# A change to a kernel

A Trainium2 kernel in Tile for eight cores. Each change is traced through the code before it is run; then its result is given, and at the end why.

## The inputs

From the reference program:

~~~python
kernel_name = 'mk_perceiver_d1_seqx_r2_924c67'
~~~

The reference program's inputs, by name, type and shape, before any split over the cores:

~~~text
x: bfloat16 [16, 128, 512]
ctx_1024: bfloat16 [16, 2048, 512]
L0_xattn_wq: bfloat16 [512, 512]
L0_xattn_bq: bfloat16 [512]
L0_xattn_wk: bfloat16 [512, 512]
L0_xattn_bk: bfloat16 [512]
L0_xattn_wv: bfloat16 [512, 512]
L0_xattn_bv: bfloat16 [512]
L0_xattn_wo: bfloat16 [512, 512]
L0_xattn_bo: bfloat16 [512]
L0_attn_ln1_scale: bfloat16 [512]
L0_attn_ln1_bias: bfloat16 [512]
L0_attn_wq: bfloat16 [512, 16, 32]
L0_attn_wk: bfloat16 [512, 16, 32]
L0_attn_wv: bfloat16 [512, 16, 32]
L0_attn_wo: bfloat16 [16, 32, 512]
L0_attn_ln2_scale: bfloat16 [512]
L0_attn_ln2_bias: bfloat16 [512]
L0_attn_w1: bfloat16 [512, 2048]
L0_attn_b1: bfloat16 [2048]
L0_attn_w2: bfloat16 [2048, 512]
L0_attn_b2: bfloat16 [512]
L0_ffn_w_gate: bfloat16 [1408, 512]
L0_ffn_w_up: bfloat16 [1408, 512]
L0_ffn_w_down: bfloat16 [512, 1408]
~~~

## The kernel

This version passes the check below. Lines that stand in the diff are not repeated here, as marked.

~~~python
import concourse.bass as bass
import concourse.tile as tile
from concourse import mybir
F32 = mybir.dt.float32
BF = mybir.dt.bfloat16
# ... lines 6 to 11 stand in the diff
S = 2048
SCALE = 1.0 / (32.0 ** 0.5)
C6 = (1.0 / 6.0) * (1.0 + 2.0 ** -22)
def input_shard_spec():
    return {
        "x": (ALLC, None, None),
        "ctx_1024": (ALLC, None, None),
        "L0_ffn_w_gate": (ALLC, None),
        "L0_ffn_w_up": (ALLC, None),
        "L0_ffn_w_down": (ALLC, None),
    }
def kernel(tc, ins, outs):
    nc = tc.nc
    out = outs[0]
    V, A, P, T, SY = nc.vector, nc.scalar, nc.gpsimd, nc.tensor, nc.sync
    from contextlib import ExitStack
    with ExitStack() as st:
        sb = st.enter_context(tc.sbuf_pool(name="sb", bufs=1))
        sb2 = st.enter_context(tc.sbuf_pool(name="sb2", bufs=2))
        sbc = st.enter_context(tc.sbuf_pool(name="sbc", bufs=8))
        ps_s = st.enter_context(tc.psum_pool(name="ps_s", bufs=1))
        ps_o = st.enter_context(tc.psum_pool(name="ps_o", bufs=2))
# ... lines 34 to 80 stand in the diff
        dsh = wsh[0:64, 2048:3456]
# ... lines 82 to 100 stand in the diff
            SY.dma_start(out=t[:], in_=ins["L0_attn_w1"][:, c * 512:(c + 1) * 512].rearrange("(k p) n -> p k n", p=128))
            w1.append(t)
        for c in range(4):
            t = sbc.tile([128, 4, 512], BF, name="ctxraw")
# ... lines 105 to 113 stand in the diff
        def ln_stats(src, tag):
            st6 = sb2.tile([128, 6], F32, name="st6")
            V.bn_stats(st6[:], src)
            mv = sb2.tile([128, 2], F32, name="mv")
            V.bn_aggr(mv[:], st6[:])
            return mv
        def rstd_of(mv, specs, tag):
            n = len(specs)
            ve = sb2.tile([128, n], F32, name="ve")
            for i, (m, a) in enumerate(specs):
                V.tensor_scalar(out=ve[:, i:i + 1], in0=mv[:, 1:2], scalar1=m, scalar2=a, op0=ALU.mult, op1=ALU.add)
# ... lines 125 to 135 stand in the diff
            am = sb2.tile([npart, nb], F32, name="q_am")
            V.tensor_reduce(out=am[:], in_=s3, axis=AX.X, op=ALU.max, apply_absolute_value=True)
            sc = sb2.tile([npart, nb], F32, name="q_sc")
            V.tensor_scalar(out=sc[:], in0=am[:], scalar1=C6, scalar2=1e-12, op0=ALU.mult, op1=ALU.max)
            inv = sb2.tile([npart, nb], F32, name="q_inv")
            V.reciprocal(inv[:], sc[:])
            bc = lambda t: t[:].unsqueeze(2).broadcast_to([npart, nb, 16])
            return s3, bc(sc), bc(inv)
        def quant(src, npart, n, dst, a, m):
            s3, sc, inv = quant_scale(src, npart, n)
            a3 = a.rearrange("p (b k) -> p b k", k=16)
            V.tensor_tensor(out=a3, in0=s3, in1=inv, op=ALU.mult)
            A.activation(out=m, in_=a, func=AF.Abs, scale=4194304.0)
            V.scalar_tensor_tensor(out=a, in0=m, scalar=6291456.0, in1=a, op0=ALU.max, op1=ALU.add)
            V.scalar_tensor_tensor(out=a, in0=m, scalar=6291456.0, in1=a, op0=ALU.max, op1=ALU.subtract)
            V.scalar_tensor_tensor(out=dst.rearrange("p (b k) -> p b k", k=16), in0=a3, scalar=-1.0,
                                   in1=sc, op0=ALU.mult, op1=ALU.mult)
        def quant_pool(src, npart, n, dst, a, m):
            s3, sc, inv = quant_scale(src, npart, n)
            a3 = a.rearrange("p (b k) -> p b k", k=16)
            P.tensor_tensor(out=a3, in0=s3, in1=inv, op=ALU.mult)
            A.activation(out=m, in_=a, func=AF.Abs, scale=4194304.0)
            P.tensor_scalar(out=m, in0=m, scalar1=6291456.0, scalar2=None, op0=ALU.max)
# ... lines 159 to 222 stand in the diff
            for bk in range(2):
                o4 = O[bk][:, 0:264].rearrange("p (s d) -> p s d", d=33)
                rl = sb2.tile([128, 8], F32, name="rl")
                V.reciprocal(rl[:], o4[:, :, 32])
                for rr in range(2):
                    V.tensor_tensor(out=d5[:, bk * 2 + rr], in0=o4[:, rr * 4:rr * 4 + 4, 0:32],
                                    in1=rl[:, rr * 4:rr * 4 + 4].unsqueeze(2).broadcast_to([128, 4, 32]), op=ALU.mult)
        wmine = sb.tile([128, 2112], BF, name="wmine")
        wall = sb.tile([128, 8, 2112], BF, name="wall")
# ... lines 232 to 293 stand in the diff
                pq = wt([128, 4, 128])
                for g in range(4):
                    for k in range(4):
                        T.matmul(pq[:, g, :], lhsT=w[:, k, g * 128:(g + 1) * 128], rhs=zT[:, k, :], start=(k == 0), stop=(k == 3))
# ... lines 298 to 320 stand in the diff
                    slot = rr * 4 + g
                    T.matmul(O[slot // 8][:, (slot % 8) * 33:(slot % 8) * 33 + 33], lhsT=am[:, rr, g, :], rhs=va[:, 4 * g + rr, :],
                             start=True, stop=True, skip_group_check=True)
            at = sbt.tile([128, 512], BF, name="ao_")
            heads_out(O, at[:])
# ... lines 326 to 350 stand in the diff
                pm = wt([128, 4, 128])
                for mi in range(4):
                    for k in range(4):
# ... lines 354 to 371 stand in the diff
            V.tensor_scalar(out=x3[:], in0=x2[:], scalar1=mv[:, 0:1], scalar2=r[:, 0:1], op0=ALU.subtract, op1=ALU.mult)
# ... lines 373 to 438 stand in the diff
~~~

## The check

Each version is built for the chip and then run in the instruction-level simulator with its race detector on. The run must end, and the outputs must be finite and agree with the reference within bounds. A version can fail by a data race, a semaphore race, a deadlock, NaN or inf, wrong values, a read of memory that it has not written, or a refusal by the build. The simulator fills memory that was never written with NaN and refuses most reads of bytes that still belong to an earlier tile. Tile gives a tile its slot at its first write; tiles of one tag take their slots in the order in which the code first writes them, while other ready work may be reordered; a deadlock over slots is found when the kernel is built. The race detector takes semaphore waits and drains, with what follows from them, as order. Queue order serves between TensorE's matmuls and transposes, except in the row-tile case below; on another engine it does not order a compute instruction's write after an earlier compute instruction's read, whatever the distance. It also counts as data races, when nothing orders them, two engines on one PSUM bank and 32-partition quadrant, reads included; two matmuls from different row tiles of one tiling mode into one bank and quadrant; and two Pool instructions in which different Q7 cores both read or both write the same 16 partitions, the cores being counted from each operand's start partition. A wait on an engine's compute instruction covers its earlier compute instructions. Most reads of SBUF or PSUM bytes last written under another tensor's name are refused, padding included.

## Change 1, to the kernel above

~~~diff
--- before.py
+++ after.py
@@ -6,6 +6,7 @@
 ALU = mybir.AluOpType
 AF = mybir.ActivationFunctionType
 AX = mybir.AxisListType
+ET = mybir.EngineType
 ALLC = ("core_a", "core_b", "hbm")
 GROUPS = [list(range(8))]
 NB = 2
@@ -34,47 +35,53 @@
         ps_w = st.enter_context(tc.psum_pool(name="ps_w", bufs=2))
         att = ExitStack()
         sb3 = att.enter_context(tc.sbuf_pool(name="sb3", bufs=2))
-        tp = [st.enter_context(tc.sbuf_pool(name="tpA", bufs=1)), None] if False else [None, None]
+        sb4 = att.enter_context(tc.sbuf_pool(name="sb4", bufs=1))
+        tp = [None, None]
+        ms = st.enter_context(tc.manual_schedule(engines={ET.PE, ET.Activation, ET.DVE, ET.Pool}))
         ident = sb.tile([128, 128], BF, name="ident")
-        V.memset(ident[:], 1.0)
+        P.memset(ident[:], 1.0)
         P.affine_select(out=ident[:], in_=ident[:], compare_op=ALU.is_equal, fill=0.0, base=0,
                         pattern=[[-1, 128]], channel_multiplier=1)
-        mask = sb.tile([128, 128], BF, name="mask")
-        V.memset(mask[:], 1.0)
-        P.affine_select(out=mask[:], in_=mask[:], compare_op=ALU.is_ge, fill=0.0, base=0,
+        mhalf = sb.tile([128, 2], F32, name="mhalf")
+        P.memset(mhalf[:], -0.5)
+        nmask = sb.tile([128, 128], BF, name="nmask")
+        P.memset(nmask[:], 0.0)
+        P.affine_select(out=nmask[:], in_=nmask[:], compare_op=ALU.is_ge, fill=-1e30, base=0,
                         pattern=[[1, 128]], channel_multiplier=-1)
-        mhalf = sb.tile([128, 2], F32, name="mhalf")
-        V.memset(mhalf[:], -0.5)
+        VVt = [sb4.tile([128, 4, 16, 33], BF, name=f"VV{i}") for i in range(2)]
+        for t in VVt:
+            P.memset(t[:, :, :, 32:33], 1.0)
         xs = sb.tile([128, NB, 512], BF, name="xs")
-        ctx_raw = [[], []]
-        def load_ctx(b, c, split=1):
-            src = ins["ctx_1024"][b, :, :].rearrange("(p n) h -> p n h", n=16)
+        ctx_raw = []
+        def load_ctx(n, split=1):
+            src = ins["ctx_1024"][n // 4, :, :].rearrange("(p n) h -> p n h", n=16)
             t = sbc.tile([128, 4, 512], BF, name="ctxraw")
             w = 4 // split
+            c = n % 4
             for i in range(split):
                 SY.dma_start(out=t[:, i * w:(i + 1) * w, :], in_=src[:, c * 4 + i * w:c * 4 + (i + 1) * w, :])
-            ctx_raw[b].append(t)
-        def load_w(key, kt, n, eng, rr=None):
-            t = sb.tile([128, kt, n], BF, name=dict(L0_attn_wo="w_L0_xattn_wq").get(key, "w_" + key))
+            ctx_raw.append(t)
+        def load_w(key, rr=None):
+            t = sb.tile([128, 4, 512], BF, name=dict(L0_attn_wo="w_L0_xattn_wq").get(key, "w_" + key))
             ap = ins[key]
             flat = ap.rearrange(rr) if rr else ap
-            eng.dma_start(out=t[:], in_=flat.rearrange("(k p) n -> p k n", p=128))
+            SY.dma_start(out=t[:], in_=flat.rearrange("(k p) n -> p k n", p=128))
             return t
-        load_ctx(0, 0, 2)
+        A.dma_start(out=xs[:], in_=ins["x"][:, :, :].rearrange("b p h -> p b h"))
+        load_ctx(0, 2)
         rows = sb.tile([44, 128], BF, name="rows")
         r0 = 0
         OFF = {}
-        A.dma_start(out=xs[:], in_=ins["x"][:, :, :].rearrange("b p h -> p b h"))
         for key, nr in [("L0_xattn_bq", 4), ("L0_xattn_bk", 4), ("L0_xattn_bv", 4), ("L0_attn_ln1_scale", 4),
                         ("L0_attn_ln1_bias", 4), ("L0_attn_ln2_scale", 4), ("L0_attn_ln2_bias", 4), ("L0_attn_b1", 16)]:
-            (A if r0 < 12 else P).dma_start(out=rows[r0:r0 + nr, :], in_=ins[key][:].rearrange("(g p) -> g p", p=128))
+            A.dma_start(out=rows[r0:r0 + nr, :], in_=ins[key][:].rearrange("(g p) -> g p", p=128))
             OFF[key] = r0
             r0 += nr
-        wk = load_w("L0_xattn_wk", 4, 512, SY)
-        wv = load_w("L0_xattn_wv", 4, 512, SY)
-        wq = load_w("L0_xattn_wq", 4, 512, SY)
-        for c in range(1, 4):
-            load_ctx(0, c)
+        wk = load_w("L0_xattn_wk")
+        wq = load_w("L0_xattn_wq")
+        wv = load_w("L0_xattn_wv")
+        for n in range(1, 4):
+            load_ctx(n)
         wsh = sb.tile([128, 4096], BF, name="gat")
         gsh = wsh[0:88, 0:1024].rearrange("p (j h) -> p j h", j=2)
         ush = wsh[0:88, 1024:2048].rearrange("p (j h) -> p j h", j=2)
@@ -82,19 +89,19 @@
         SY.dma_start(out=gsh, in_=ins["L0_ffn_w_gate"][:, :].rearrange("(p j) h -> p j h", j=2))
         SY.dma_start(out=ush, in_=ins["L0_ffn_w_up"][:, :].rearrange("(p j) h -> p j h", j=2))
         SY.dma_start(out=dsh, in_=ins["L0_ffn_w_down"][:, :])
-        load_ctx(1, 0)
-        wo = load_w("L0_xattn_wo", 4, 512, SY)
+        load_ctx(4)
+        load_ctx(5)
+        wo = load_w("L0_xattn_wo")
         bo_b = sb.tile([128, 512], BF, name="bo_b")
         SY.dma_start(out=bo_b[:], in_=ins["L0_xattn_bo"][:].unsqueeze(0).broadcast_to([128, 512]))
-        load_ctx(1, 1)
         b2_b = sb.tile([128, 512], BF, name="b2_b")
         SY.dma_start(out=b2_b[:], in_=ins["L0_attn_b2"][:].unsqueeze(0).broadcast_to([128, 512]))
-        aq = load_w("L0_attn_wq", 4, 512, SY, "d h m -> d (h m)")
-        ak = load_w("L0_attn_wk", 4, 512, SY, "d h m -> d (h m)")
-        av = load_w("L0_attn_wv", 4, 512, SY, "d h m -> d (h m)")
-        load_ctx(1, 2)
-        ao = load_w("L0_attn_wo", 4, 512, SY, "h m d -> (h m) d")
-        load_ctx(1, 3)
+        aq = load_w("L0_attn_wq", "d h m -> d (h m)")
+        ak = load_w("L0_attn_wk", "d h m -> d (h m)")
+        av = load_w("L0_attn_wv", "d h m -> d (h m)")
+        load_ctx(6)
+        load_ctx(7)
+        ao = load_w("L0_attn_wo", "h m d -> (h m) d")
         w1, w2 = [], []
         for c in range(4):
             t = sbc.tile([128, 4, 512], BF, name="ctxraw")
@@ -105,9 +112,6 @@
             SY.dma_start(out=t[:], in_=ins["L0_attn_w2"][c * 512:(c + 1) * 512, :].rearrange("(k p) n -> p k n", p=128))
             w2.append(t)
         cols = sb.tile([128, 44], F32, name="cols")
-        pt = ps_w.tile([128, 44], BF, name="pw")
-        T.transpose(pt[:], rows[:], ident[0:44, 0:44])
-        V.tensor_copy(cols[:], pt[:])
         def col(key, i):
             o = OFF[key] + i
             return cols[:, o:o + 1]
@@ -125,11 +129,6 @@
             r = sb2.tile([128, n], F32, name="rstd")
             P.tensor_tensor(out=r[:], in0=ve[:], in1=mhalf[:, 0:n], op=ALU.pow)
             return r
-        def transpose4(src, n=4):
-            p = ps_w.tile([128, n, 128], BF, name="pw")
-            for i in range(n):
-                T.transpose(p[:, i, :], src[:, i * 128:(i + 1) * 128], ident[:])
-            return p
         def quant_scale(src, npart, n):
             nb = n // 16
             s3 = src.rearrange("p (b k) -> p b k", k=16)
@@ -159,64 +158,85 @@
             P.tensor_tensor(out=a, in0=a, in1=m, op=ALU.add)
             P.tensor_tensor(out=a, in0=a, in1=m, op=ALU.subtract)
             P.tensor_tensor(out=dst.rearrange("p (b k) -> p b k", k=16), in0=a3, in1=sc, op=ALU.mult)
-        QT = []
-        for b in range(NB):
+        QT, xnTs, xns = [None, None], [None, None], [None, None]
+        def q_ln(b):
             mv = ln_stats(xs[:, b, :], "q")
             r = rstd_of(mv, [(1.0, 1e-5)], "q")
-            xn = sb2.tile([128, 512], BF, name="xn")
+            xn = xns[b] = sb2.tile([128, 512], BF, name="xn")
             V.tensor_scalar(out=xn[:], in0=xs[:, b, :], scalar1=mv[:, 0:1], scalar2=r[:, 0:1], op0=ALU.subtract, op1=ALU.mult)
-            p = transpose4(xn[:])
-            xnT = sb2.tile([128, 4, 128], BF, name="xnT")
-            V.tensor_copy(xnT[:], p[:])
+        def q_tr(b):
+            p = ps_w.tile([128, 4, 128], BF, name="pw")
+            for i in range(4):
+                T.transpose(p[:, i, :], xns[b][:, i * 128:(i + 1) * 128], ident[:])
+            xnTs[b] = sb2.tile([128, 4, 128], BF, name="xnT")
+            V.tensor_copy(xnTs[b][:], p[:])
+        def q_mm(b):
             pq = ps_w.tile([128, 4, 128], F32, name="pw")
             for g in range(4):
                 for k in range(4):
-                    T.matmul(pq[:, g, :], lhsT=wq[:, k, g * 128:(g + 1) * 128], rhs=xnT[:, k, :], start=(k == 0), stop=(k == 3))
-            qt = sb.tile([128, 4, 128], BF, name=f"QT{b}")
+                    T.matmul(pq[:, g, :], lhsT=wq[:, k, g * 128:(g + 1) * 128], rhs=xnTs[b][:, k, :], start=(k == 0), stop=(k == 3))
+            QT[b] = sb.tile([128, 4, 128], BF, name=f"QT{b}")
             for g in range(4):
-                V.tensor_scalar(out=qt[:, g, :], in0=pq[:, g, :], scalar1=col("L0_xattn_bq", g), scalar2=None, op0=ALU.add)
-            QT.append(qt)
-        x1s = [None, None]
-        KTs, VVs, Os = [None, None], [None, None], [None, None]
-        def proj_chunk(b, c):
-            KT = KTs[b] = sb3.tile([128, 4, 512], BF, name="KT")
-            VV = VVs[b] = sb3.tile([128, 4, 16, 33], BF, name="VV")
-            P.memset(VV[:, :, :, 32:33], 1.0)
-            ctxT = sb3.tile([128, 4, 512], BF, name="ctxT")
-            for hp in range(2):
+                V.tensor_scalar(out=QT[b][:, g, :], in0=pq[:, g, :], scalar1=col("L0_xattn_bq", g), scalar2=None, op0=ALU.add)
+        KTs, VVs, cTs, Os = {}, {}, {}, [None, None]
+        def pT(n, hp):
+            def f():
+                if hp == 0:
+                    cTs[n] = sb3.tile([128, 4, 512], BF, name="ctxT")
                 p = ps_w.tile([128, 2, 512], BF, name="pw")
                 for hh in range(2):
                     for j in range(4):
                         T.transpose(p[:, hh, j * 128:(j + 1) * 128],
-                                    ctx_raw[b][c][:, j, (hp * 2 + hh) * 128:(hp * 2 + hh + 1) * 128], ident[:])
-                V.tensor_copy(ctxT[:, hp * 2:hp * 2 + 2, :], p[:])
-            for g in range(4):
+                                    ctx_raw[n][:, j, (hp * 2 + hh) * 128:(hp * 2 + hh + 1) * 128], ident[:])
+                V.tensor_copy(cTs[n][:, hp * 2:hp * 2 + 2, :], p[:])
+            return f
+        def pK(n, g):
+            def f():
+                if g == 0:
+                    KTs[n] = sb3.tile([128, 4, 512], BF, name="KT")
                 p = ps_w.tile([128, 512], F32, name="pw")
                 for k in range(4):
-                    T.matmul(p[:], lhsT=wk[:, k, g * 128:(g + 1) * 128], rhs=ctxT[:, k, :], start=(k == 0), stop=(k == 3))
-                V.tensor_scalar(out=KT[:, g, :], in0=p[:], scalar1=col("L0_xattn_bk", g), scalar2=None, op0=ALU.add)
-            for j in range(4):
+                    T.matmul(p[:], lhsT=wk[:, k, g * 128:(g + 1) * 128], rhs=cTs[n][:, k, :], start=(k == 0), stop=(k == 3))
+                V.tensor_scalar(out=KTs[n][:, g, :], in0=p[:], scalar1=col("L0_xattn_bk", g), scalar2=None, op0=ALU.add)
+            return f
+        def pV(n, j):
+            def f():
+                VVs[n] = VVt[n % 2]
                 p = ps_w.tile([128, 512], F32, name="pw")
                 for k in range(4):
-                    T.matmul(p[:], lhsT=ctxT[:, k, j * 128:(j + 1) * 128], rhs=wv[:, k, :], start=(k == 0), stop=(k == 3))
-                A.copy(VV[:, j, :, 0:32], p[:].rearrange("p (h d) -> p h d", d=32))
-        def attn_kt(b, kt):
-            if kt == 0:
-                Os[b] = [ps_o.tile([128, 512], F32, name="Ob") for _ in range(2)]
-            O, KT, VV = Os[b], KTs[b], VVs[b]
+                    T.matmul(p[:], lhsT=cTs[n][:, k, j * 128:(j + 1) * 128], rhs=wv[:, k, :], start=(k == 0), stop=(k == 3))
+                src = p[:].rearrange("p (h d) -> p h d", d=32)
+                if j % 2 == 0:
+                    V.tensor_copy(VVs[n][:, j, :, 0:32], src)
+                else:
+                    A.copy(VVs[n][:, j, :, 0:32], src)
+            return f
+        def pieces(n):
+            t = [pT(n + 1, 0), pT(n + 1, 1)] if n < 7 else []
+            k = [pK(n, g) for g in range(4)]
+            v = [pV(n, j) for j in range(4)]
+            return k + [v[0]] + t[:1] + v[1:3] + t[1:] + v[3:]
+        def scores(n, j):
+            b = n // 4
             sps = ps_s.tile([128, 4, 512], F32, name="S")
             for g in range(4):
                 for r in range(4):
-                    T.matmul(sps[:, r, g * 128:(g + 1) * 128], lhsT=KT[32 * r:32 * r + 32, g, (kt % 4) * 128:(kt % 4) * 128 + 128],
+                    T.matmul(sps[:, r, g * 128:(g + 1) * 128], lhsT=KTs[n][32 * r:32 * r + 32, g, j * 128:j * 128 + 128],
                              rhs=QT[b][32 * r:32 * r + 32, g, :], start=True, stop=True)
             pr = sb3.tile([128, 4, 4, 128], BF, name="Pr")
             A.activation(out=pr[:].rearrange("p r g q -> p r (g q)"), in_=sps[:], func=AF.Exp, scale=SCALE)
+            return pr
+        def pv(n, j, pr):
+            b, kt = n // 4, (n % 4) * 4 + j
+            if kt == 0:
+                Os[b] = [ps_o.tile([128, 512], F32, name="Ob") for _ in range(2)]
+            O = Os[b]
             for r in range(4):
                 for g in range(4):
                     h = 4 * g + r
                     slot = r * 4 + g
                     o = O[slot // 8][:, (slot % 8) * 33:(slot % 8) * 33 + 33]
-                    T.matmul(o, lhsT=pr[:, r, g, :], rhs=VV[:, kt % 4, h, :], start=(kt == 0 and slot % 8 == 0), stop=(kt == 15),
+                    T.matmul(o, lhsT=pr[:, r, g, :], rhs=VVs[n][:, j, h, :], start=(kt == 0 and slot % 8 == 0), stop=(kt == 15),
                              skip_group_check=True)
         def heads_out(O, dst):
             d5 = dst.rearrange("p (g r d) -> p r g d", g=4, r=4)
@@ -232,62 +252,96 @@
         def ffn_weights():
             qa = sb.tile([88, 1024], F32, name="qa_w")
             qm = sb.tile([88, 1024], F32, name="qm_w")
+            jobs = [(wsh[0:88, 0:1024], 88, 1024), (wsh[0:88, 1024:2048], 88, 1024),
+                    (wsh[0:64, 2048:2752], 64, 704), (wsh[0:64, 2752:3456], 64, 704)]
+            for i, (qd, npt, n) in enumerate(jobs):
+                yield
+                s3, sc, inv = quant_scale(qd, npt, n)
+                a, m = qa[0:npt, 0:n], qm[0:npt, 0:n]
+                a3 = a.rearrange("p (b k) -> p b k", k=16)
+                P.tensor_tensor(out=a3, in0=s3, in1=inv, op=ALU.mult)
+                yield
+                yield
+                A.activation(out=m, in_=a, func=AF.Abs, scale=4194304.0)
+                P.tensor_scalar(out=m, in0=m, scalar1=6291456.0, scalar2=None, op0=ALU.max)
+                P.tensor_tensor(out=a, in0=a, in1=m, op=ALU.add)
+                P.tensor_tensor(out=a, in0=a, in1=m, op=ALU.subtract)
+                P.tensor_tensor(out=qd.rearrange("p (b k) -> p b k", k=16), in0=a3, in1=sc, op=ALU.mult)
+            yield
             for i in range(2):
                 qd = wsh[0:88, i * 1024:(i + 1) * 1024]
-                quant_pool(qd, 88, 1024, qd, qa[:], qm[:])
                 dst = wmine[:, i * 704:(i + 1) * 704].rearrange("p (k c j) -> p j k c", k=4, j=2)
                 for j in range(2):
                     p = ps_w.tile([128, 4, 88], BF, name="pw")
                     for k in range(4):
                         T.transpose(p[:, k, :], qd[:, j * 512 + k * 128:j * 512 + (k + 1) * 128], ident[0:88, 0:88])
                     V.tensor_copy(dst[:, j], p[:])
-            for i in range(2):
-                qd = wsh[0:64, 2048 + i * 704:2048 + (i + 1) * 704]
-                quant_pool(qd, 64, 704, qd, qa[0:64, 0:704], qm[0:64, 0:704])
+                    yield
+            yield
+            yield
             dst = wmine[:, 1408:2112].rearrange("p (i d) -> p i d", d=64)
             p = ps_w.tile([128, 11, 64], BF, name="pw")
             for i in range(11):
                 T.transpose(p[:, i, :], dsh[:, i * 128:(i + 1) * 128], ident[0:64, 0:64])
             V.tensor_copy(dst, p[:])
+            yield
             with tc.collective(replica_groups=GROUPS, shared_outs=[wall[:]], sems=1) as cc:
                 (recv,) = cc.sems
                 inc = cc.remote_dma_broadcast_einops(wall[:], wmine[:], remote_sem=recv, repeat="R p f -> S p R f")
                 cc.wait_inc(recv, inc, acquire=[wall[:]])
         outs_sb = sb.tile([128, NB, 512], BF, name="outs_sb")
-        gat = [None, None]
+        sbt2 = [None, None]
         def tail(b):
             sbt = tp[b]
-            wt = lambda sh, dt=F32: (ps_w.tile(sh, dt, name="pw") if b == 0 else ps_o.tile(sh, dt, name="Ob"))
+            cnt = [0]
+            def wt(sh, dt=F32):
+                cnt[0] += 1
+                if b == 1 and cnt[0] % 2:
+                    return ps_o.tile(sh, dt, name="Ob")
+                return ps_w.tile(sh, dt, name="pw")
             def tr4(src, n=4):
                 p = wt([128, n, 128], BF)
                 for i in range(n):
                     T.transpose(p[:, i, :], src[:, i * 128:(i + 1) * 128], ident[:])
                 return p
+            def affine4(dst, p, s, o):
+                for k in range(4):
+                    if k % 2 == 0:
+                        V.tensor_scalar(out=dst[:, k, :], in0=p[:, k, :], scalar1=col(s, k), scalar2=col(o, k), op0=ALU.mult, op1=ALU.add)
+                    else:
+                        A.activation(out=dst[:, k, :], in_=p[:, k, :], func=AF.Identity, scale=col(s, k), bias=col(o, k))
             ao_ = sbt.tile([128, 512], BF, name="ao_")
             heads_out(Os[b], ao_[:])
+            xb = sbt.tile([128, 512], F32, name="xb")
+            P.tensor_tensor(out=xb[:], in0=xs[:, b, :], in1=bo_b[:], op=ALU.add)
+            yield
             p = tr4(ao_[:])
             aoT = sbt.tile([128, 4, 128], BF, name="aoT")
             for k in range(4):
-                V.tensor_scalar(out=aoT[:, k, :], in0=p[:, k, :], scalar1=col("L0_xattn_bv", k), scalar2=None, op0=ALU.add)
-            xb = sbt.tile([128, 512], F32, name="xb")
-            P.tensor_tensor(out=xb[:], in0=xs[:, b, :], in1=bo_b[:], op=ALU.add)
+                if k % 2 == 0:
+                    V.tensor_scalar(out=aoT[:, k, :], in0=p[:, k, :], scalar1=col("L0_xattn_bv", k), scalar2=None, op0=ALU.add)
+                else:
+                    A.activation(out=aoT[:, k, :], in_=p[:, k, :], func=AF.Identity, bias=col("L0_xattn_bv", k))
+            yield
             pw = wt([128, 512])
             for k in range(4):
                 T.matmul(pw[:], lhsT=aoT[:, k, :], rhs=wo[:, k, :], start=(k == 0), stop=(k == 3))
             x1 = sbt.tile([128, 512], F32, name="x1")
             V.tensor_tensor(out=x1[:], in0=pw[:], in1=xb[:], op=ALU.add)
-            yield
             mv = ln_stats(x1[:], "l1")
             r = rstd_of(mv, [(1.0, 1e-5), (1.0 + 1e-6, 1e-11)], "l1")
-            y0 = sbt.tile([128, 512], F32, name="y0")
             z = sbt.tile([128, 512], BF, name="z")
             V.tensor_scalar(out=z[:], in0=x1[:], scalar1=mv[:, 0:1], scalar2=r[:, 1:2], op0=ALU.subtract, op1=ALU.mult)
-            V.tensor_scalar(out=y0[:], in0=x1[:], scalar1=mv[:, 0:1], scalar2=r[:, 0:1], op0=ALU.subtract, op1=ALU.mult)
+            y0 = sbt.tile([128, 512], F32, name="y0")
+            P.tensor_scalar(out=y0[:], in0=x1[:], scalar1=mv[:, 0:1], scalar2=r[:, 0:1], op0=ALU.subtract, op1=ALU.mult)
+            base = sbt.tile([128, 512], F32, name="xb")
+            P.tensor_tensor(out=base[:], in0=x1[:], in1=b2_b[:], op=ALU.add)
+            yield
             p = tr4(z[:])
             zT = sbt.tile([128, 4, 128], BF, name="zT")
-            for k in range(4):
-                V.tensor_scalar(out=zT[:, k, :], in0=p[:, k, :], scalar1=col("L0_attn_ln1_scale", k),
-                                scalar2=col("L0_attn_ln1_bias", k), op0=ALU.mult, op1=ALU.add)
+            affine4(zT, p, "L0_attn_ln1_scale", "L0_attn_ln1_bias")
+            va = sbt.tile([128, 16, 33], BF, name="va")
+            P.memset(va[:, :, 32:33], 1.0)
             yield
             qk = []
             for w, nm in ((aq, "fq"), (ak, "fk")):
@@ -298,23 +352,31 @@
                 f = sbt.tile([128, 4, 128], BF, name=nm)
                 V.tensor_scalar(out=f[:], in0=pq[:], scalar1=0.0, scalar2=0.001, op0=ALU.max, op1=ALU.add)
                 qk.append(f)
+                yield
             fq, fk = qk
-            pv = wt([128, 512])
+            pv_ = wt([128, 512])
             for k in range(4):
-                T.matmul(pv[:], lhsT=zT[:, k, :], rhs=av[:, k, :], start=(k == 0), stop=(k == 3))
-            va = sbt.tile([128, 16, 33], BF, name="va")
-            P.memset(va[:, :, 32:33], 1.0)
-            A.copy(va[:, :, 0:32], pv[:].rearrange("p (h d) -> p h d", d=32))
-            yield
-            sps = ps_s.tile([128, 4, 512], F32, name="S")
-            for g in range(4):
-                for rr in range(4):
-                    T.matmul(sps[:, rr, g * 128:(g + 1) * 128], lhsT=fk[32 * rr:32 * rr + 32, g, :],
-                             rhs=fq[32 * rr:32 * rr + 32, g, :], start=True, stop=True)
+                T.matmul(pv_[:], lhsT=zT[:, k, :], rhs=av[:, k, :], start=(k == 0), stop=(k == 3))
+            A.copy(va[:, :, 0:32], pv_[:].rearrange("p (h d) -> p h d", d=32))
+            yield
             am = sbt.tile([128, 4, 4, 128], BF, name="am")
+            if b == 1:
+                sps = ps_s.tile([128, 4, 512], F32, name="S")
             for rr in range(4):
-                V.tensor_tensor(out=am[:, rr], in0=sps[:, rr, :].rearrange("p (g q) -> p g q", g=4),
-                                in1=mask[:].unsqueeze(1).broadcast_to([128, 4, 128]), op=ALU.mult)
+                bank = sps[:, rr, :] if b == 1 else wt([128, 512])[:]
+                T.matmul(bank.rearrange("p (g q) -> p g q", g=4), lhsT=ident[:], rhs=nmask[:].unsqueeze(1).broadcast_to([128, 4, 128]),
+                         start=True, stop=False, skip_group_check=True)
+                for g in range(4):
+                    T.matmul(bank[:, g * 128:(g + 1) * 128], lhsT=fk[32 * rr:32 * rr + 32, g, :],
+                             rhs=fq[32 * rr:32 * rr + 32, g, :], start=False, stop=True, skip_group_check=True)
+                dst = am[:, rr].rearrange("p g q -> p (g q)")
+                if rr % 2 == 0:
+                    V.tensor_scalar(out=dst, in0=bank, scalar1=0.0, scalar2=None, op0=ALU.max)
+                else:
+                    A.activation(out=dst, in_=bank, func=AF.Relu)
+                if rr == 1:
+                    yield
+            yield
             O = [wt([128, 512]) for _ in range(2)]
             for rr in range(4):
                 for g in range(4):
@@ -326,25 +388,24 @@
             yield
             p = tr4(at[:])
             atT = sbt.tile([128, 4, 128], BF, name="aoT")
-            V.tensor_copy(atT[:], p[:])
+            V.tensor_copy(atT[:, 0:2], p[:, 0:2])
+            A.copy(atT[:, 2:4], p[:, 2:4])
+            yield
             pw = wt([128, 512])
             for k in range(4):
                 T.matmul(pw[:], lhsT=atT[:, k, :], rhs=ao[:, k, :], start=(k == 0), stop=(k == 3))
             xa = sbt.tile([128, 512], F32, name="xa")
             V.tensor_tensor(out=xa[:], in0=pw[:], in1=y0[:], op=ALU.add)
-            base = sbt.tile([128, 512], F32, name="xb")
-            P.tensor_tensor(out=base[:], in0=x1[:], in1=b2_b[:], op=ALU.add)
-            P.tensor_tensor(out=base[:], in0=base[:], in1=xa[:], op=ALU.add)
             mv = ln_stats(xa[:], "l2")
             r = rstd_of(mv, [(1.0, 1e-6)], "l2")
             y = sbt.tile([128, 512], BF, name="z")
             V.tensor_scalar(out=y[:], in0=xa[:], scalar1=mv[:, 0:1], scalar2=r[:, 0:1], op0=ALU.subtract, op1=ALU.mult)
+            P.tensor_tensor(out=base[:], in0=base[:], in1=xa[:], op=ALU.add)
             yield
             p = tr4(y[:])
             yT = sbt.tile([128, 4, 128], BF, name="zT")
-            for k in range(4):
-                V.tensor_scalar(out=yT[:, k, :], in0=p[:, k, :], scalar1=col("L0_attn_ln2_scale", k),
-                                scalar2=col("L0_attn_ln2_bias", k), op0=ALU.mult, op1=ALU.add)
+            affine4(yT, p, "L0_attn_ln2_scale", "L0_attn_ln2_bias")
+            yield
             u = sbt.tile([128, 16, 128], BF, name="u")
             o1 = OFF["L0_attn_b1"]
             for mq in range(4):
@@ -354,18 +415,17 @@
                         T.matmul(pm[:, mi, :], lhsT=w1[mq][:, k, mi * 128:(mi + 1) * 128], rhs=yT[:, k, :], start=(k == 0), stop=(k == 3))
                 V.tensor_tensor(out=u[:, mq * 4:mq * 4 + 4, :], in0=pm[:],
                                 in1=cols[:, o1 + mq * 4:o1 + mq * 4 + 4].unsqueeze(2).broadcast_to([128, 4, 128]), op=ALU.add)
+                if b == 1:
+                    A.activation(out=u[:, mq * 4:mq * 4 + 4, :], in_=u[:, mq * 4:mq * 4 + 4, :], func=AF.Gelu_apprx_tanh)
                 yield
             if b == 0:
                 A.activation(out=u[:], in_=u[:], func=AF.Gelu_apprx_tanh)
-            else:
-                for mq in range(4):
-                    A.activation(out=u[:, mq * 4:mq * 4 + 4, :], in_=u[:, mq * 4:mq * 4 + 4, :], func=AF.Gelu_apprx_tanh)
+                yield
             pw = wt([128, 512])
             for m in range(16):
                 T.matmul(pw[:], lhsT=u[:, m, :], rhs=w2[m // 4][:, m % 4, :], start=(m == 0), stop=(m == 15))
             x2 = sbt.tile([128, 512], F32, name="x1")
             V.tensor_tensor(out=x2[:], in0=pw[:], in1=base[:], op=ALU.add)
-            yield "mlp"
             mv = ln_stats(x2[:], "l3")
             r = rstd_of(mv, [(1.0, 1e-5)], "l3")
             x3 = sbt.tile([128, 512], F32, name="xb")
@@ -373,66 +433,130 @@
             xq = sbt.tile([128, 512], BF, name="z")
             qa = sbt.tile([128, 512], F32, name="xa")
             quant(x3[:], 128, 512, xq[:], qa[:], x3[:])
+            yield
             p = tr4(xq[:])
             xqT = sbt.tile([128, 4, 128], BF, name="zT")
-            V.tensor_copy(xqT[:], p[:])
+            V.tensor_copy(xqT[:, 0:2], p[:, 0:2])
+            A.copy(xqT[:, 2:4], p[:, 2:4])
             yield
             hq = sbt.tile([128, 1408], BF, name="hq")
             hqT = sbt.tile([128, 11, 128], BF, name="hqT")
-            done = 0
-            pd = ps_s.tile([128, 4, 512], F32, name="S") if b == 1 else None
-            for rp in range(4):
-                pg = wt([128, 2, 176])
-                pu = wt([128, 2, 176])
+            hs = {}
+            ptile = ps_s.tile([128, 4, 512], F32, name="S") if b == 1 else None
+            def gu_mm(rp):
+                pg = ptile[:, rp, 0:352] if b == 1 else wt([128, 352])[:]
+                pu = wt([128, 352])
                 for k in range(4):
-                    T.matmul(pg[:], lhsT=xqT[:, k, :], rhs=wall[:, 2 * rp:2 * rp + 2, k * 176:(k + 1) * 176], start=(k == 0), stop=(k == 3))
+                    T.matmul(pg.rearrange("p (a c) -> p a c", a=2), lhsT=xqT[:, k, :], rhs=wall[:, 2 * rp:2 * rp + 2, k * 176:(k + 1) * 176], start=(k == 0), stop=(k == 3))
                 for k in range(4):
-                    T.matmul(pu[:], lhsT=xqT[:, k, :], rhs=wall[:, 2 * rp:2 * rp + 2, 704 + k * 176:704 + (k + 1) * 176], start=(k == 0), stop=(k == 3))
-                th = sbt2[b].tile([128, 2, 176], F32, name="th")
-                A.activation(out=th[:], in_=pg[:], func=AF.Tanh, scale=0.5)
-                h = sbt2[b].tile([128, 2, 176], F32, name="h")
-                V.scalar_tensor_tensor(out=h[:], in0=th[:], scalar=1.0, in1=pg[:], op0=ALU.add, op1=ALU.mult)
+                    T.matmul(pu[:].rearrange("p (a c) -> p a c", a=2), lhsT=xqT[:, k, :], rhs=wall[:, 2 * rp:2 * rp + 2, 704 + k * 176:704 + (k + 1) * 176], start=(k == 0), stop=(k == 3))
+                return pg, pu
+            def gu_a(rp, pg, pu):
+                th = sbt2[b].tile([128, 352], F32, name="th")
+                A.activation(out=th[:], in_=pg, func=AF.Tanh, scale=0.5)
+                h = sbt2[b].tile([128, 352], F32, name="h")
+                V.scalar_tensor_tensor(out=h[:], in0=th[:], scalar=1.0, in1=pg, op0=ALU.add, op1=ALU.mult)
                 V.scalar_tensor_tensor(out=h[:], in0=h[:], scalar=0.5, in1=pu[:], op0=ALU.mult, op1=ALU.mult)
-                hf = h[:].rearrange("p a c -> p (a c)")
-                quant(hf, 128, 352, hq[:, rp * 352:(rp + 1) * 352], th[:].rearrange("p a c -> p (a c)"), hf)
-                new = (rp + 1) * 352 // 128
+                s3, sc, inv = quant_scale(h[:], 128, 352)
+                a = th[:]
+                P.tensor_tensor(out=a.rearrange("p (b k) -> p b k", k=16), in0=s3, in1=inv, op=ALU.mult)
+                A.activation(out=h[:], in_=a, func=AF.Abs, scale=4194304.0)
+                hs[rp] = (a, h[:], sc)
+            def gu_b(rp):
+                a, m, sc = hs[rp]
+                V.scalar_tensor_tensor(out=a, in0=m, scalar=6291456.0, in1=a, op0=ALU.max, op1=ALU.add)
+                V.scalar_tensor_tensor(out=a, in0=m, scalar=6291456.0, in1=a, op0=ALU.max, op1=ALU.subtract)
+                V.scalar_tensor_tensor(out=hq[:, rp * 352:(rp + 1) * 352].rearrange("p (b k) -> p b k", k=16),
+                                       in0=a.rearrange("p (b k) -> p b k", k=16), scalar=-1.0, in1=sc, op0=ALU.mult, op1=ALU.mult)
+            def gu_t(rp):
+                done, new = rp * 352 // 128, (rp + 1) * 352 // 128
                 p = tr4(hq[:, done * 128:new * 128], new - done)
-                V.tensor_copy(hqT[:, done:new, :], p[:])
-                done = new
-                yield
+                if b == 0:
+                    V.tensor_copy(hqT[:, done:new, :], p[:])
+                else:
+                    A.copy(hqT[:, done:new, :], p[:])
+            if b == 0:
+                for rp in range(6):
+                    gu = gu_mm(rp) if rp < 4 else None
+                    if 1 <= rp <= 4:
+                        gu_b(rp - 1)
+                    if rp < 4:
+                        gu_a(rp, *gu)
+                    if rp >= 2:
+                        gu_t(rp - 2)
+                    yield
+            else:
+                gus = [gu_mm(rp) for rp in range(4)]
+                for rp in range(6):
+                    if rp < 4:
+                        gu_a(rp, *gus[rp])
+                    if 1 <= rp <= 4:
+                        gu_b(rp - 1)
+                    if rp >= 2:
+                        gu_t(rp - 2)
             pw = wt([128, 512])
             for i in range(11):
                 T.matmul(pw[:], lhsT=hqT[:, i, :], rhs=wall[:, :, 1408 + i * 64:1408 + (i + 1) * 64], start=(i == 0), stop=(i == 10))
             V.tensor_tensor(out=outs_sb[:, b, :], in0=pw[:], in1=x2[:], op=ALU.add)
-            gat[b] = sb.tile([128, 8, 512], BF, name="gat")
-            with tc.collective(replica_groups=GROUPS, shared_outs=[gat[b][:]], sems=1) as cc:
+            yield
+        def gather_out(b):
+            gat = sb.tile([128, 8, 512], BF, name="gat")
+            with tc.collective(replica_groups=GROUPS, shared_outs=[gat[:]], sems=1) as cc:
                 (recv,) = cc.sems
-                inc = cc.remote_dma_broadcast_einops(gat[b][:], outs_sb[:, b, :], remote_sem=recv, repeat="R p f -> S p R f")
-                cc.wait_inc(recv, inc, acquire=[gat[b][:]])
-            SY.dma_start(out=out[:, :, :].rearrange("(r b) p h -> b p r h", b=NB)[b], in_=gat[b][:])
-            yield "end"
-        sbt2 = [None, None]
+                inc = cc.remote_dma_broadcast_einops(gat[:], outs_sb[:, b, :], remote_sem=recv, repeat="R p f -> S p R f")
+                cc.wait_inc(recv, inc, acquire=[gat[:]])
+            SY.dma_start(out=out[:, :, :].rearrange("(r b) p h -> b p r h", b=NB)[b], in_=gat[:])
+        q_ln(0)
+        pt = ps_w.tile([128, 44], BF, name="pw")
+        T.transpose(pt[:], rows[:], ident[0:44, 0:44])
+        V.tensor_copy(cols[:], pt[:])
+        pT(0, 0)()
+        pT(0, 1)()
+        q_tr(0)
+        for g in range(4):
+            pK(0, g)()
+        q_mm(0)
+        q_ln(1)
+        fw = ffn_weights()
         tA = None
-        for b in range(NB):
-            for c in range(4):
-                proj_chunk(b, c)
-                for j in range(4):
-                    attn_kt(b, c * 4 + j)
-                    if tA is not None:
-                        if next(tA) == "mlp":
-                            tA_rest, tA = tA, None
-                if b == 0 and c == 1:
-                    ffn_weights()
-            if b == 0:
+        for n in range(8):
+            if n == 0:
+                todo = [[pV(0, j) for j in range(4)] + [pT(1, 0), pT(1, 1)]]
+                nx = pieces(1)
+                todo += [nx[0:3], nx[3:6], nx[6:]]
+            elif n < 7:
+                nx = pieces(n + 1)
+                todo = [nx[0:2], nx[2:4], nx[4:7], nx[7:]]
+            else:
+                todo = [[], [], [], []]
+            if n == 1:
+                todo[0].append(lambda: q_tr(1))
+                todo[1].append(lambda: q_mm(1))
+            for j in range(4):
+                pr = scores(n, j)
+                if tA is not None:
+                    next(tA, None)
+                for f in todo[j]:
+                    f()
+                if n < 4:
+                    next(fw, None)
+                pv(n, j, pr)
+                if tA is not None:
+                    next(tA, None)
+            if n == 3:
+                for _ in fw:
+                    pass
                 tp[0] = st.enter_context(tc.sbuf_pool(name="tpA", bufs=1, side="right"))
                 sbt2[0] = st.enter_context(tc.sbuf_pool(name="tpA2", bufs=1, side="right"))
                 tA = tail(0)
+                next(tA)
+        for _ in tA:
+            pass
         att.close()
         tp[1] = st.enter_context(tc.sbuf_pool(name="tpB", bufs=1, reuse_waits="tile"))
         sbt2[1] = st.enter_context(tc.sbuf_pool(name="tpB2", bufs=2, reuse_waits="tile"))
         tB = tail(1)
-        tails = [tB, tA_rest]
-        while tails:
-            for t in list(tails):
-                if next(t, "end") == "end":
-                    tails.remove(t)
+        gather_out(0)
+        for _ in tB:
+            pass
+        gather_out(1)
~~~

### Trace

1. Hunks in order.
- `ET` is added.
- A pool `sb4` and `manual_schedule` over PE, Activation, DVE and Pool are added. The memsets move to Pool, `mask` becomes the additive `nmask`, and `VVt` holds two permanent tiles.
- The loads are renumbered 0 to 7 and reordered on SY. All row loads are on ACT.
- The `cols` transpose moves to the later main sequence.
- The Q path splits into `q_ln`, `q_tr`, `q_mm`. The projection becomes `pT`, `pK`, `pV`; attention becomes `scores` and `pv`.
- `ffn_weights` becomes a generator.
- `tail` has more yields, splits reads over V and A, masks through PE, and pipelines the gate/up part.
- `gather_out` and a new driver loop close the kernel.

2. PSUM total. `S` is 4×512 fp32, four banks; `Ob` has two; `pw` has two. That makes eight, the full count, unchanged.

3. Under a written order, can any slot wait form a cycle? An instruction waits only on earlier ones provided each evicted tile has all its accessors written earlier. Tags are taken one at a time.
- `ctxT`, bufs 2: `pieces(n)` holds `pT(n+1, ..)`. Loop 0 runs `pT(1)` in `todo[0]`, after `pV(0,0..3)`; `pieces(1)` then writes cTs[2] over cTs[0], whose last reader `pV(0,3)` is already written. Loop 3 runs `pieces(4)` and writes cTs[5] over cTs[3], whose pieces ran in loop 2. Loop 6 runs `pieces(7)` with `t` empty: eight items, slices 2, 2, 3, 1. None is lost.
- `KT`, bufs 2: loop n writes KT[n+1] over KT[n-1], last read by `scores(n-1,3)`.
- `VVt[n % 2]`: `pV(n+1)` overwrites columns 0:32 after `pv(n-1,3)`. Column 32 keeps its 1.0 from Pool, so all 33 columns are written.
- `Pr`, bufs 2: each is used in its own j step.

4. Do `Ob` tiles collide between batches? `Os[1]` is first written by `pv(4,0)`. `next(tA)` after n=3 runs `heads_out(Os[0], ...)`, so its readers come first. In tail(1), `wt` uses `Ob` on odd counts, and its first use follows `heads_out(Os[1])`. This closes by that order.

5. Can `pw` with two slots jam in tail(0)? Every tile is copied out before the next yield. `O` takes both slots, then `heads_out` reads them before yielding. `gu_mm` takes both, `gu_a` reads both, and only then does `gu_t` ask for one. In tail(1) the four `pu` tiles alternate between pools, two and two, exactly filling them; the first `gu_t` comes after `gu_a(2)`, so a slot is freeable.

6. `th`, `h` and `q_sc`. For b == 0 the pool has bufs 1, but `gu_b(rp - 1)` is written before `gu_a(rp, *gu)`, so one slot serves. For b == 1 the order is a0, a1, b0, a2, b1, t0, with two slots, and a2 follows b0. `q_sc` has two buffers and the same lifetimes. The `ffn_weights` jobs hold `sc` across two yields, but no other `quant_scale` runs before n=3 ends, where `for _ in fw` drains it.

7. `hqT` coverage: rp 0 to 3 gives block ranges 0:2, 2:5, 5:8, 8:11. Blocks 2:5 end at column 640, below 704, so `gu_b(1)` has written them. All eleven are covered.

8. DMA slots. Eight ctx tiles fill `ctxraw`; w1 and w2 follow. `w2[3]` waits for ctx 7, read by `pT(7)` in loop 5, j=2 and j=3. By count of yields the `u` matmuls begin at loop 5, j=2, needing `w1` over ctx 0 to 3, long released. The `w2` matmul is in the 19th segment, loop 6, j=0, after `pT(7)`. `ao` shares the `wq` slot, last read by `q_mm(1)` in loop 1; PE up to there needs only ctx 0 to 2, which SY issues before it. No cycle.

9. The mask. `affine_select` on `nmask` keeps 0 where q − p ≥ 0 and fills −1e30 elsewhere, the old orientation. `lhsT=ident` gives nmask[p,q], since the products 0 × −1e30 are zeros, not NaN. Its `start=True` clears the bank and sets bits on all 512 columns, so the `start=False` products add. This is the rule of the Trainium skill's page on PSUM. −1e30 plus a product stays very negative; max or Relu gives 0. Unmasked sums are positive since `fq` and `fk` are at least 0.001, so Relu changes nothing.

10. Is there a row-tile race there? The identity product uses all 128 rows; `fk` uses rows 32rr to 32rr+31. They are of different tiling modes, and within one bank only one 32-row tile writes. `rr` changes the bank in `S`. With `pw`, a slot is reused only after the reads of the tile that held it. Per the check, queue order serves otherwise.

11. Two engines reading one bank: `affine4` has V read k=0, 2 and A read k=1, 3 of the same `p`; `atT` and `xqT` split similarly. Unordered, these would be collisions, as the PSUM page warns. Both operate on one tile, and Tile serializes any same-bank pair of two engines within a tensor. The reads are therefore ordered; only time is lost.

12. Legality. New Pool operands (`y0`, `base`, `th`, `h`, memsets) are all SBUF. V takes one PSUM input in each `scalar_tensor_tensor`. `scale=col(..)` and `bias=col(..)` are fp32 [128,1] columns, filled before `pK(0)`. Writes to PSUM come only from PE.

13. In-place tags: `base` (`xb`) is written after x1's read of the earlier `xb`; `x2` reuses `x1` after `y0` and `base` have read it; `x3` takes `xb` after `x2` read `base`. `qa` takes `xa` after `base`'s final add. All written orders hold.

14. Collectives: `gat` serves wsh, then gather 0, then gather 1, each after the earlier readers. Pool may stall at a wait, but the sends are written before it and all cores run the same order. `VVs`, `Os`, `QT` are set before use; QT[1] comes in loop 1, needed in loop 4. Removed `mask`, `transpose4`, `x1s` have no printed use left.

15. Space: the two VV tiles move from `sb3` to `sb4`, equal size; `mask` gives way to `nmask`. Growth is slight.

16. Weighing: no fault is met. The riskiest new access is the V and A reading of one `pw` bank in `affine4`, closed by Tile's same-bank ordering within a tensor. Next is the identity product followed by a 32-row accumulate, closed by the different tiling modes. What `manual_schedule` does beyond keeping the written order is not printed. A pass is forecast.

Verdict before the run: it passes the check (chance of passing: 77 in 100).

### Result

The version passed the check.

## Why change 1 passed

A near version deadlocked:

~~~text
concourse.bass_interp.DeadlockException: Deadlock detected!
Tile pw_2217 (needed by I-2218, InstMatmult from kernel.py::206) is waiting for a slot of tag 'pw' (without tag= or offset=, a tile's tag is its name) of pool 'ps_w' (bufs=2); all of that tag's slots are held by pw_2191, pw_2192.
Tile th_2201 (needed by I-2202, InstActivation from kernel.py::455) is waiting for a slot of tag 'th' (without tag= or offset=, a tile's tag is its name) of pool 'tpA2' (bufs=1); all of that tag's slots are held by th_2159.
If the tiles on a line above must be live at the same time, raise bufs= for their tag or give some of them another tag.
[cut]
~~~

From that version to this one:

~~~diff
--- before.py
+++ after.py
@@ -36,4 +36,5 @@
         att = ExitStack()
         sb3 = att.enter_context(tc.sbuf_pool(name="sb3", bufs=2))
+        sb4 = att.enter_context(tc.sbuf_pool(name="sb4", bufs=1))
         tp = [None, None]
         ms = st.enter_context(tc.manual_schedule(engines={ET.PE, ET.Activation, ET.DVE, ET.Pool}))
@@ -48,5 +49,5 @@
         P.affine_select(out=nmask[:], in_=nmask[:], compare_op=ALU.is_ge, fill=-1e30, base=0,
                         pattern=[[1, 128]], channel_multiplier=-1)
-        VVt = [sb3.tile([128, 4, 16, 33], BF, name=f"VV{i}") for i in range(2)]
+        VVt = [sb4.tile([128, 4, 16, 33], BF, name=f"VV{i}") for i in range(2)]
         for t in VVt:
             P.memset(t[:, :, :, 32:33], 1.0)
@@ -477,8 +478,9 @@
             if b == 0:
                 for rp in range(6):
-                    if rp < 4:
-                        gu_a(rp, *gu_mm(rp))
+                    gu = gu_mm(rp) if rp < 4 else None
                     if 1 <= rp <= 4:
                         gu_b(rp - 1)
+                    if rp < 4:
+                        gu_a(rp, *gu)
                     if rp >= 2:
                         gu_t(rp - 2)
~~~

The easiest place to break is the `th` buffer in batch 0's gate/up pipeline. `tpA2` has `bufs=1`, and `gu_b` still reads and writes through `a`, which is `th[:]`, one trip after `gu_a` made it.

The passing order writes `gu_b(rp - 1)` before `gu_a(rp, *gu)`. The old `th` and `h` thus get their last uses before the next Tanh needs the slot. Putting `gu_mm(rp)` earlier is harmless, since `gu_b` asks for no `pw` tile.

The near version wrote `gu_a(rp, *gu_mm(rp))` first. Its message has `th_2201` waiting for an activation while `th_2159` holds the only slot: likely trip 1's Tanh against trip 0's tile. That release needs `gu_b(0)`, which on DVE stands behind `gu_a(1)`'s own `scalar_tensor_tensor`, and that needs the new `th`. `pw_2191` and `pw_2192` are likely trip 1's `pg` and `pu`, unread for the same reason, so the later matmul's `pw_2217` cannot get a slot.

The deciding rule comes from the code and the message: under `manual_schedule`, a one-slot tile's last use must not stand, in its engine's written order, behind work that needs the successor.

The VV tiles' move from `sb3` to `sb4` changes space, not this cycle.

On a chip. No chip run of this version is shown, and a pass in the simulator leaves that open.

The trace in hindsight. Step 6 decided it: "`gu_b(rp - 1)` is written before `gu_a(rp, *gu)`, so one slot serves", which is the difference from the deadlocked run. Step 16 ranked `affine4` as riskiest, but the near run points to step 6's line.

Step 14 is false in "Pool may stall at a wait", as said of `cc.wait_inc`, which by default executes nothing and holds no engine: this core's later accesses of the `acquire=` buffer wait.

Recounted and right: eight banks; pieces 2, 2, 3, 1; `u` matmuls from loop 5, j=2; the `w2` segment is the 19th, in loop 6, j=0; `pT(7)` in loop 5, j=2 and j=3; `hqT` blocks 0:2, 2:5, 5:8, 8:11.

Step 12 is too wide in "one PSUM input in each `scalar_tensor_tensor`": that holds for the two in `gu_a`, while those in `gu_b` and `quant` have none, which is legal too.

The pass settles steps 10 and 11 for the checker only. Step 16 left `manual_schedule` beyond written order open.

To carry over. When a loop is software-pipelined under a manual schedule, list for each single-buffer tag the last use of the old tile and the first write of the new one, and check that the former does not stand, in its engine's written order, behind work that needs the new tile, counting the later-stage work that still uses the old tile.
